# Patch-token LayerNorm: centring moved from VectorE to ScalarE, gain moved to GpSimd, with the semaphores re-threaded

A Trainium2 kernel in raw Bass, reviewed for correctness before it was run.

## The reference

~~~python
import numpy as np
import jax
import jax.numpy as jnp
def _softmax(x, axis=-1):
    return jax.nn.softmax(x, axis=axis)
def _gelu(x):
    return jax.nn.gelu(x, approximate=True)
def _silu(x):
    return jax.nn.silu(x)
def _sigmoid(x):
    return jax.nn.sigmoid(x)
def _layernorm(x, axis=-1, eps=1e-05):
    m = jnp.mean(x, axis=axis, keepdims=True)
    v = jnp.var(x, axis=axis, keepdims=True)
    return (x - m) / jnp.sqrt(v + eps)
def _scatter_add(tgt, idx, src, axis=0):
    return tgt.at[idx].add(src)
def _segment_sum(src, seg, n):
    return jax.ops.segment_sum(src, seg, n)
kernel_name = 'mk_early_fusion_d1_tok_img512_r4_610bca'
def setup_inputs(seed: int=0):
    np.random.seed(seed)
    _w = jnp.asarray
    def _rec_inputs():
        import jax
        import jax.numpy as jnp
        _rk = jax.random.key(seed)
        x = -0.000356955 + 1 * jax.random.normal(jax.random.fold_in(_rk, 1), (64, 3, 96, 96), jnp.float32)
        txt = -3.85354e-11 + 0.999983 * jax.random.normal(jax.random.fold_in(_rk, 2), (64, 77, 128), jnp.float32)
        return (x, txt)
    x, txt = _rec_inputs()
    def _L0_tok_setup():
        import jax, jax.numpy as jnp
        import numpy as np
        P = 16
        SHIFT = P // 2
        EPS = 1e-05
        def _shift2d(img, dy, dx):
            H, W = (img.shape[2], img.shape[3])
            pad = ((0, 0), (0, 0), (max(dy, 0), max(-dy, 0)), (max(dx, 0), max(-dx, 0)))
            z = jnp.pad(img, pad)
            return z[:, :, max(-dy, 0):max(-dy, 0) + H, max(-dx, 0):max(-dx, 0) + W]
        def _patchify(img):
            B, C, H, W = img.shape
            nH, nW = (H // P, W // P)
            t = img.reshape(B, C, nH, P, nW, P).transpose(0, 2, 4, 1, 3, 5)
            return t.reshape(B, nH * nW, C * P * P)
        key = jax.random.key(seed)
        ks = jax.random.split(key, 8)
        B, C, H, Wd = (128, 3, 224, 224)
        embed_dim = 128
        d_main = embed_dim // 2
        d_shift = embed_dim // 8
        fan_in = C * P * P
        std = 0.02
        x = jax.random.normal(ks[0], (B, C, H, Wd), dtype=jnp.float32)
        W_main = jax.random.normal(ks[1], (d_main, fan_in), dtype=jnp.float32) * std
        b_main = jnp.zeros((d_main,), dtype=jnp.float32)
        W_sx = jax.random.normal(ks[2], (d_shift, fan_in), dtype=jnp.float32) * std
        b_sx = jnp.zeros((d_shift,), dtype=jnp.float32)
        W_sy = jax.random.normal(ks[3], (d_shift, fan_in), dtype=jnp.float32) * std
        b_sy = jnp.zeros((d_shift,), dtype=jnp.float32)
        ln_g = jnp.ones((embed_dim,), dtype=jnp.float32)
        ln_b = jnp.zeros((embed_dim,), dtype=jnp.float32)
        return {'x': x, 'W_main': W_main, 'b_main': b_main, 'W_sx': W_sx, 'b_sx': b_sx, 'W_sy': W_sy, 'b_sy': b_sy, 'ln_g': ln_g, 'ln_b': ln_b}
    _L0_tok_all = _L0_tok_setup()
    _L0_tok_in = {k: v for k, v in _L0_tok_all.items() if k in ('W_main', 'b_main', 'W_sx', 'b_sx', 'W_sy', 'b_sy', 'ln_g', 'ln_b')}
    del _L0_tok_all
    def _L0_attn_setup():
        import jax, jax.numpy as jnp
        import numpy as np
        HEADS = 8
        DIM_HEAD = 64
        key = jax.random.key(seed)
        ks = jax.random.split(key, 4)
        B, S, D = (4, 512, 128)
        inner = HEADS * DIM_HEAD
        hidden_states = jax.random.normal(ks[0], (B, S, D), dtype=jnp.float32)
        Wq = jax.random.normal(ks[1], (D, inner), dtype=jnp.float32) / np.sqrt(D)
        Wkv = jax.random.normal(ks[2], (D, 2 * inner), dtype=jnp.float32) / np.sqrt(D)
        Wo = jax.random.normal(ks[3], (inner, D), dtype=jnp.float32) / np.sqrt(inner)
        bo = jnp.zeros((D,), dtype=jnp.float32)
        return {'hidden_states': hidden_states, 'Wq': Wq, 'Wkv': Wkv, 'Wo': Wo, 'bo': bo}
    _L0_attn_all = _L0_attn_setup()
    _L0_attn_in = {k: v for k, v in _L0_attn_all.items() if k in ('Wq', 'Wkv', 'Wo', 'bo')}
    del _L0_attn_all
    def _L0_ffn_setup():
        import jax, jax.numpy as jnp
        import numpy as np
        D_MODEL = 128
        D_FF = 128
        N_EXPERTS = 16
        TOP_K = 3
        BATCH, SEQ = (1, 512)
        def _swiglu(combined):
            gate, up = jnp.split(combined, 2, axis=-1)
            return jax.nn.silu(gate) * up
        key = jax.random.key(seed)
        ks = jax.random.split(key, 6)
        x = jax.random.normal(ks[0], (BATCH, SEQ, D_MODEL), dtype=jnp.float32)
        gate_w = 0.01 * jax.random.normal(ks[1], (N_EXPERTS, D_MODEL), dtype=jnp.float32)
        expert_bias = jnp.zeros((N_EXPERTS,), dtype=jnp.float32)
        shared_gate_up = 0.02 * jax.random.normal(ks[2], (2 * D_FF, D_MODEL), dtype=jnp.float32)
        shared_down = 0.02 * jax.random.normal(ks[3], (D_MODEL, D_FF), dtype=jnp.float32)
        expert_gate_up = 0.02 * jax.random.normal(ks[4], (N_EXPERTS, 2 * D_FF, D_MODEL), dtype=jnp.float32)
        expert_down = 0.02 * jax.random.normal(ks[5], (N_EXPERTS, D_MODEL, D_FF), dtype=jnp.float32)
        return {'x': x, 'gate_w': gate_w, 'expert_bias': expert_bias, 'shared_gate_up': shared_gate_up, 'shared_down': shared_down, 'expert_gate_up': expert_gate_up, 'expert_down': expert_down}
    _L0_ffn_all = _L0_ffn_setup()
    _L0_ffn_in = {k: v for k, v in _L0_ffn_all.items() if k in ('gate_w', 'expert_bias', 'shared_gate_up', 'shared_down', 'expert_gate_up', 'expert_down')}
    del _L0_ffn_all
    return {'x': x, 'txt': txt, 'L0_tok_W_main': _L0_tok_in['W_main'], 'L0_tok_b_main': _L0_tok_in['b_main'], 'L0_tok_W_sx': _L0_tok_in['W_sx'], 'L0_tok_b_sx': _L0_tok_in['b_sx'], 'L0_tok_W_sy': _L0_tok_in['W_sy'], 'L0_tok_b_sy': _L0_tok_in['b_sy'], 'L0_tok_ln_g': _L0_tok_in['ln_g'], 'L0_tok_ln_b': _L0_tok_in['ln_b'], 'L0_attn_Wq': _L0_attn_in['Wq'], 'L0_attn_Wkv': _L0_attn_in['Wkv'], 'L0_attn_Wo': _L0_attn_in['Wo'], 'L0_attn_bo': _L0_attn_in['bo'], 'L0_ffn_gate_w': _L0_ffn_in['gate_w'], 'L0_ffn_expert_bias': _L0_ffn_in['expert_bias'], 'L0_ffn_shared_gate_up': _L0_ffn_in['shared_gate_up'], 'L0_ffn_shared_down': _L0_ffn_in['shared_down'], 'L0_ffn_expert_gate_up': _L0_ffn_in['expert_gate_up'], 'L0_ffn_expert_down': _L0_ffn_in['expert_down']}
def reference(x, txt, L0_tok_W_main, L0_tok_b_main, L0_tok_W_sx, L0_tok_b_sx, L0_tok_W_sy, L0_tok_b_sy, L0_tok_ln_g, L0_tok_ln_b, L0_attn_Wq, L0_attn_Wkv, L0_attn_Wo, L0_attn_bo, L0_ffn_gate_w, L0_ffn_expert_bias, L0_ffn_shared_gate_up, L0_ffn_shared_down, L0_ffn_expert_gate_up, L0_ffn_expert_down):
    import jax
    import jax.numpy as jnp
    def _L0_tok_ref(x, W_main, b_main, W_sx, b_sx, W_sy, b_sy, ln_g, ln_b):
        import jax, jax.numpy as jnp
        import numpy as np
        P = 16
        SHIFT = P // 2
        EPS = 1e-05
        def _shift2d(img, dy, dx):
            H, W = (img.shape[2], img.shape[3])
            pad = ((0, 0), (0, 0), (max(dy, 0), max(-dy, 0)), (max(dx, 0), max(-dx, 0)))
            z = jnp.pad(img, pad)
            return z[:, :, max(-dy, 0):max(-dy, 0) + H, max(-dx, 0):max(-dx, 0) + W]
        def _patchify(img):
            B, C, H, W = img.shape
            nH, nW = (H // P, W // P)
            t = img.reshape(B, C, nH, P, nW, P).transpose(0, 2, 4, 1, 3, 5)
            return t.reshape(B, nH * nW, C * P * P)
        def proj(img, W, b):
            return jnp.einsum('bnf,of->bno', _patchify(img), W) + b
        main = proj(x, W_main, b_main)
        xl = proj(_shift2d(x, 0, -SHIFT), W_sx, b_sx)
        xr = proj(_shift2d(x, 0, SHIFT), W_sx, b_sx)
        yu = proj(_shift2d(x, -SHIFT, 0), W_sy, b_sy)
        yd = proj(_shift2d(x, SHIFT, 0), W_sy, b_sy)
        tok = jnp.concatenate([main, xl, xr, yu, yd], axis=-1)
        mu = jnp.mean(tok, axis=-1, keepdims=True)
        var = jnp.mean(jnp.square(tok - mu), axis=-1, keepdims=True)
        return (tok - mu) * jax.lax.rsqrt(var + EPS) * ln_g + ln_b
    def _L0_attn_ref(hidden_states, Wq, Wkv, Wo, bo):
        import jax, jax.numpy as jnp
        import numpy as np
        HEADS = 8
        DIM_HEAD = 64
        B, S, D = hidden_states.shape
        H, dh = (HEADS, DIM_HEAD)
        q = hidden_states @ Wq
        kv = hidden_states @ Wkv
        k, v = jnp.split(kv, 2, axis=-1)
        q = q.reshape(B, S, H, dh)
        k = k.reshape(B, S, H, dh)
        v = v.reshape(B, S, H, dh)
        scale = (1.0 / jnp.sqrt(jnp.float32(dh))).astype(jnp.bfloat16).astype(jnp.float32)
        scores = jnp.einsum('bqhd,bkhd->bhqk', q * scale, k).astype(jnp.bfloat16)
        probs = jax.nn.softmax(scores, axis=-1)
        out = jnp.einsum('bhqk,bkhd->bqhd', probs.astype(jnp.float32), v)
        out = out.astype(jnp.bfloat16)
        out = out.reshape(B, S, H * dh).astype(jnp.float32)
        return out @ Wo + bo
    def _L0_ffn_ref(x, gate_w, expert_bias, shared_gate_up, shared_down, expert_gate_up, expert_down):
        import jax, jax.numpy as jnp
        import numpy as np
        D_MODEL = 128
        D_FF = 128
        N_EXPERTS = 16
        TOP_K = 3
        BATCH, SEQ = (1, 512)
        def _swiglu(combined):
            gate, up = jnp.split(combined, 2, axis=-1)
            return jax.nn.silu(gate) * up
        B, S, D = x.shape
        xf = x.reshape(-1, D)
        shared_out = _swiglu(xf @ shared_gate_up.T) @ shared_down.T
        logits = xf @ gate_w.T
        affinity = jax.nn.sigmoid(logits)
        routing_scores = affinity + expert_bias
        _, sel = jax.lax.top_k(routing_scores, TOP_K)
        sel_aff = jnp.take_along_axis(affinity, sel, axis=1)
        gating = sel_aff / (sel_aff.sum(axis=-1, keepdims=True) + 1e-09)
        combined = jnp.einsum('td,efd->tef', xf, expert_gate_up)
        hidden = _swiglu(combined)
        expert_out = jnp.einsum('tef,edf->ted', hidden, expert_down)
        sel_out = jnp.take_along_axis(expert_out, sel[:, :, None], axis=1)
        routed_out = jnp.einsum('tk,tkd->td', gating, sel_out)
        out = shared_out + routed_out
        return out.reshape(B, S, D)
    h = _L0_tok_ref(x, L0_tok_W_main, L0_tok_b_main, L0_tok_W_sx, L0_tok_b_sx, L0_tok_W_sy, L0_tok_b_sy, L0_tok_ln_g, L0_tok_ln_b)
    h = jnp.concatenate([h, txt], axis=1)
    h = h + _L0_attn_ref(_layernorm(h, axis=-1), L0_attn_Wq, L0_attn_Wkv, L0_attn_Wo, L0_attn_bo)
    h = h + _L0_ffn_ref(_layernorm(h, axis=-1), L0_ffn_gate_w, L0_ffn_expert_bias, L0_ffn_shared_gate_up, L0_ffn_shared_down, L0_ffn_expert_gate_up, L0_ffn_expert_down)
    return h
_drawn_inputs = setup_inputs
def setup_inputs(seed=0):
    import zlib
    import numpy as np
    out = dict(_drawn_inputs(seed))
    spreads = {'L0_tok_b_main': (0.0, 0.1),
     'L0_tok_b_sx': (0.0, 0.1),
     'L0_tok_b_sy': (0.0, 0.1),
     'L0_tok_ln_g': (1.0, 0.2),
     'L0_tok_ln_b': (0.0, 0.1),
     'L0_attn_bo': (0.0, 0.1),
     'L0_ffn_expert_bias': (0.0, 0.8)}
    factors = {'L0_ffn_gate_w': 8.0,
     'L0_ffn_shared_gate_up': 8.0,
     'L0_ffn_shared_down': 8.0,
     'L0_ffn_expert_gate_up': 8.0,
     'L0_ffn_expert_down': 8.0}
    for name, (base, spread) in spreads.items():
        noise = np.random.default_rng([zlib.crc32(name.encode()), seed]).standard_normal(out[name].shape)
        drawn = base * np.exp(spread * noise) if base else spread * noise
        out[name] = jnp.asarray(drawn.astype(out[name].dtype))
    for name, factor in factors.items():
        out[name] = (out[name] * factor).astype(out[name].dtype)
    return out
~~~

## The kernel before

This version passed the check below.

Parts that the change does not touch are left out, as marked.

~~~python
from contextlib import ExitStack
import numpy as np
import concourse.bass as bass
from concourse import mybir
FP32 = mybir.dt.float32
FP32R = mybir.dt.float32r
BF16 = mybir.dt.bfloat16
U32 = mybir.dt.uint32
I32 = mybir.dt.int32
ALU = mybir.AluOpType
ACT = mybir.ActivationFunctionType
AX = mybir.AxisListType
B = 64
SIDE = 6
IMG = SIDE * SIDE
TXT = 77
T = IMG + TXT
D = 128
H, DH = 8, 64
NC = H * DH // 128
NE, TOPK, F = 16, 3, 128
OCT = 8
NOCT = B // OCT
GRP = 4
GT = GRP * T
NKC = 6
OI = OCT * IMG
XB = 4
PAIR = 2 * IMG
NPAIR = OCT // 2
TP = T + 1
TR = 256
CAP = B * T + TR
ROW = D + 4 * TOPK
IDS, ALSO, GATES, DESTS = (slice(D + i * TOPK, D + (i + 1) * TOPK) for i in range(4))
TWICE = slice(D, D + 2 * TOPK)
FACTS = slice(D + 2 * TOPK, ROW)
PAYS = 2 * OCT
TB = TR // 2
NTILE = -(-((B * T * TOPK + NE * (TB - 1)) // TB) // 2)
SAME = -(-(B * T * TOPK - NE * TB) // TR)
EARLY_B = 48
FULL = (EARLY_B * T * TOPK - NE * (TR - 1)) // TR
NLATE = 2 * (NTILE - FULL)
NPOS = FULL + NLATE
SEG = 2 * NE
RT = 12
RW = 6
AHEAD = 3
NROUND = -(-NTILE // RT)
YR = 4
NGRP = B // GRP
EVERY = 5
ROUTE_AT, RANK_AT, PLACE_AT, SEND_AT, PADS_AT = 1, 4, 5, 6, 24
FULL_READ = {EARLY_B + 8: (("table", 2),), EARLY_B + 11: (("table", 5),), EARLY_B + 14: (("tab_done", 2),)}
FULL_AT = {EARLY_B + 7 + i: part for i, part in enumerate(((0,), (1, 2), (3, 4), (), (5, 6), (7, 8), (), (9, 10), (11,)))}
LATE = 10
READ_AT = {1: (("pos_read", NGRP),), 2: (("table", LATE + 2),), 3: (("table", LATE + 8),), 4: (("table", LATE + 10), ("tab_done", 4))}
LATE_AT = {6: (0,), 9: (1,), 10: (2,), 11: (3,), 12: (4,), 14: (5,), 15: (6,), 16: (7,), 19: (8,), 20: (9,), 21: (10,)}
PLACED = {4 * q + 10: q for q in range(NGRP - 3)}
PLACED.update({B - 3: NGRP - 3, B: NGRP - 2})
ROUTE = {7: ((0,), (1,), (2,), (), (3,), ()), 8: ((4,), (5,), (6,), (), (), ()), 9: ((7,), (8,), (9,), (), (10,), (11,))}
PLACE = ((0,), (1,), (2,), (), (3,), ())
ROUTE_SOON = {7: ROUTE[7], 8: ((4,), (5,), (6,), (), (7,), (8,)), 9: ((), (), (), (), (9, 10), (11,))}
ROUTE_LAST = {7: ((0,), (1,), (2,), (3,), (4,), (5,)), 8: ((6,), (7,), (8,), (9,), (10,), (11,))}
PLACE_LAST = ((), (0,), (), (1,), (2,), (3,))
SENDS = [3 * max(0, min(n - 9, 48)) + 4 * max(0, min(n - 57, 7)) for n in range(B + 1)] + [B * TOPK - 12]
NY = B * T * TOPK
SPREAD = (slice(0, 112), slice(112, T))
EPS = 1e-5
QSCALE = 0.125
def build(nc, x, txt, w_feat, tok_bias, tok_gb, wq, wkv, wo, bo, gate_w, e_bias, w_ffn, out):
    ctx = ExitStack()
    with ctx:
        def sb(name, shape, dt=FP32):
            return ctx.enter_context(nc.sbuf_tensor(name, shape, dt))
        def sem(name):
            return ctx.enter_context(nc.semaphore(name))
        bank = [ctx.enter_context(nc.psum_tensor(f"bank{i}", [128, 512], FP32)) for i in range(6)]
        both = ctx.enter_context(nc.psum_tensor("bank67", [128, 2, 512], FP32))
# ... lines 81 to 121 left out
        ximg = [over_x2t(i * NKC * OI, NKC, OI) for i in range(XB)]
        z_all = sb("z_all", [128, 4, OI])
        zm = [z_all[:, i, :] for i in range(2)]
        zs = [z_all[:, 2 + i, :] for i in range(2)]
        xs_all = sb("xs_all", [128, RT * 2 * ROW + 2 * NPOS])
        over_xs = [xs_all[:, i * NPAIR * D:(i + 1) * NPAIR * D].rearrange("p (t d) -> p t d", t=NPAIR) for i in range(4)]
        tpre, tnorm = over_xs[0:2], over_xs[2:4]
        tb_col = sb("tb_col", [128, 1])
        tstat = sb("tstat", [128, NPAIR, 6])
        tmv = [sb(f"tmv{i}", [128, NPAIR, 2]) for i in range(2)]
        tve = [sb(f"tve{i}", [128, NPAIR]) for i in range(2)]
        trs = [sb(f"trs{i}", [128, NPAIR]) for i in range(2)]
        st1, st2 = sb("st1", [128, OCT, 6]), sb("st2", [128, 2, 6])
        mv1, mv2 = sb("mv1", [128, OCT, 2]), sb("mv2", [128, 2, 2])
        mean1 = sb("mean1", [128, B])
        rs1, rs2 = sb("rs1", [128, B]), sb("rs2", [128, 2])
        ve1, ve2 = sb("ve1", [128, B]), sb("ve2", [128, 2])
        xn = [sb(f"xn{i}", [128, D]) for i in range(2)]
        xt = [sb(f"xt{i}", [128, 2, GT], FP32R) for i in range(2)]
        qt = [sb(f"qt{i}", [128, NC, GT]) for i in range(2)]
        kt = [sb(f"kt{i}", [128, NC, GT]) for i in range(2)]
        vf = [sb(f"vf{i}", [128, H, DH + 1]) for i in range(4)]
        vr = [sb(f"vr{i}", [128, H, DH]) for i in range(4)]
        v3 = [sb(f"v3_{i}", [128, H, DH], BF16) for i in range(4)]
        def top_half(a):
# ... lines 147 to 196 left out
        sge = [sb(f"sge{i}", [128, TR]) for i in range(2)]
        hide = [sb(f"hide{i}", [128, TR]) for i in range(2)]
        yg = [x2t[:, i * GRP * TOPK * D:(i + 1) * GRP * TOPK * D].rearrange("p (b k d) -> p b k d", b=GRP, k=TOPK) for i in range(YR)]
        tab = xs_all[0:1, RT * 2 * ROW:RT * 2 * ROW + 2 * NPOS].bitcast(I32).rearrange("p (a n) -> p a n", a=2)
        sg = [qt[0][:, i, :] for i in range(2)]
        hid = [qt[1][:, i, :] for i in range(2)]
        xs_dram = nc.dram_tensor("dispatched", (NE * CAP + TR, ROW), FP32, kind="Internal").ap()
        y_dram = nc.dram_tensor("expert_rows", (NY, D), FP32, kind="Internal").ap()
        S = {}
        for name in (
            "x_in0 x_in1 x_in2 x_in3 wz_in tok_in attn_in ffn_in txt_in txt_in2 img_in0 img_in1 out_done "
            "rows_set pt_zero zs_zero ones_set id_zero id_set s1_zero s1_set iota_set iota_f "
            "z_done zs_copied zsum_done zm_copied tok_done tok_stat tok_mv tok_ve tok_rs tok_g tok_mul tok_norm "
            "st1_raw st1_done mean1_done ve1_done rs1_done xn_ready xt_done xt_copied qa_done qb_done q_copied k_copied "
            "v_done v1_done vr_done v_ready half_max "
            "s_done s_copied max_done mx2_done sub_done exp_done pt_done pt_copied av_done rec_done o_ready ot_done ot_copied "
            "y_done hb_done h_done st2_raw st2_done ve2_done rs2_done xn2_ready x2_done x2_copied lg_done lg_copied "
            "w_split xl_copied tri_zero tri_set pad_set dump_out route place chosen_done prefix_done pos_read slots_done gates_set dest_set "
            "merge table used_set tcol_done tend_done trow_done tab_done pads_out "
            "etab_done found_done gd_done t1_done xe_copied gu_done silu_e hid_e dn_done y_copied "
            "sgu_done silu_done hid_done sdn_done sh_added y01_done comb_done "
        ).split():
            S[name] = sem(name)
        for i in range(PAYS // GRP):
            S[f"sent{i}"] = sem(f"sent{i}")
# ... lines 222 to 229 left out
        def after(eng, name, n, plus=1):
            if isinstance(n, int) and n + plus <= 0:
                return
            eng.wait_ge(S[name], n + plus)
        def after_all(eng, const, *waits):
            held = [(S[name], n + plus if isinstance(n, int) else eng.to_reg(n + plus)) for name, n, plus in waits
                    if not isinstance(n, int) or n + plus > 0]
# ... lines 237 to 276 left out
        def image_rows(eng, o, i):
            after(eng, "tok_norm", o)
            for e in range(2):
                eng.dma_start(h[0:IMG, bass.ds(o * OCT + e, NPAIR, step=2), :],
                              tnorm[i][e * IMG:(e + 1) * IMG, :, :]).then_inc(S[f"img_in{i}"], 16)
        @block.sync
        def _(sp):
            sp.dma_start(wz[:, :, :], w_feat).then_inc(S["wz_in"], 16)
            sp.dma_start(tb_col[:, :], tok_bias).then_inc(S["tok_in"], 16)
            sp.dma_start(tgb[:, :, :], tok_gb.partition_broadcast(128)).then_inc(S["tok_in"], 16)
            sp.dma_start(wqkv_stage[:, 0:H * DH], wq).then_inc(S["attn_in"], 16)
            sp.dma_start(wqkv_stage[:, H * DH:], wkv).then_inc(S["attn_in"], 16)
# ... lines 289 to 345 left out
        def _(pool):
            for m in (ident, ident16):
                nc.gpsimd.memset(m[:, :], 0.0).then_inc(S["id_zero"], 1)
            nc.gpsimd.memset(s1[:, :], 0.0).then_inc(S["s1_zero"], 1)
            nc.gpsimd.memset(half[:, :], -0.5).then_inc(S["ones_set"], 1)
            for i in range(4):
                nc.gpsimd.memset(vf[i][:, :, DH:DH + 1], 1.0).then_inc(S["ones_set"], 1)
            for i in range(2):
                nc.gpsimd.memset(zs[i][:, :], 0.0).then_inc(S["zs_zero"], 1)
            pool.wait_ge(S["id_zero"], 2)
            for m in (ident, ident16):
                nc.gpsimd.affine_select(out=m[:, :], in_=m[:, :], compare_op=ALU.not_equal, fill=1.0, base=0,
                                        pattern=[[-1, 128]], channel_multiplier=1).then_inc(S["id_set"], 1)
            pool.wait_ge(S["s1_zero"], 1)
            for first, off in ((80, 80), (64, -16)):
                v = s1[:, first:first + 48].rearrange("p (a c) -> p a c", c=16)[:, 0:3:2, :]
# ... lines 362 to 377 left out
            nc.gpsimd.memset(pad[:, FACTS], 0.0).then_inc(S["pad_set"], 1)
            pool.wait_ge(S["tri_zero"], 8)
            nc.gpsimd.affine_select(out=tri16[:, :], in_=all16[:, :], compare_op=ALU.is_gt, fill=0.0, base=0,
                                    pattern=[[1, 128]], channel_multiplier=-1).then_inc(S["tri_set"], 1)
# ... lines 382 to 384 left out
            for first, value in ((0, -float(TR)), (NE, -float(TR)), (NE - 1, float(TR))):
                if first != 0:
                    pool.wait_ge(S["tri_set"], 4 if first == NE else 5)
                nc.gpsimd.affine_select(out=jump_pair[:, :], in_=jump_pair[:, :], compare_op=ALU.not_equal, fill=value, base=first,
                                        pattern=[[-1, SEG]], channel_multiplier=1).then_inc(S["tri_set"], 1)
# ... lines 390 to 395 left out
            for i, (base, value) in enumerate(((0, -1.0), (NE, -1.0), (-1, 1.0), (NE - 1, 1.0))):
                pool.wait_ge(S["tri_set"], 9 + i)
                nc.gpsimd.affine_select(out=jump_used[:, :], in_=jump_used[:, :], compare_op=ALU.not_equal, fill=value, base=base,
                                        pattern=[[-1, SEG]], channel_multiplier=1).then_inc(S["tri_set"], 1)
            pool.wait_ge(S["iota_set"], 4)
            nc.gpsimd.tensor_copy(iota[:, :], iota_i[:, :]).then_inc(S["iota_f"], 1)
            nc.gpsimd.tensor_copy(iota_t[:, :], iota_ti[:, :]).then_inc(S["iota_f"], 1)
# ... lines 403 to 407 left out
            nc.gpsimd.memset(sloti[:, :, :, :], NE * CAP + TR).then_inc(S["rows_set"], 1)
            pool.wait_ge(S["tok_in"], 32)
            pool.wait_ge(S["ones_set"], 5)
            def first_eps(o):
                after(pool, "st1_done", o)
                nc.gpsimd.tensor_scalar(ve1[0:T, o * OCT:(o + 1) * OCT], mv1[0:T, :, 1], EPS, None, ALU.add).then_inc(S["ve1_done"], 1)
            def first_pow(o):
                after(pool, "ve1_done", o)
                nc.gpsimd.tensor_tensor(rs1[0:T, o * OCT:(o + 1) * OCT], ve1[0:T, o * OCT:(o + 1) * OCT], half[0:T, :],
                                        ALU.pow).then_inc(S["rs1_done"], 1)
            def patch_scale(o, i):
                after(pool, "tok_mv", o)
                after(pool, "tok_g", o, -1)
                nc.gpsimd.tensor_scalar(tve[i][0:PAIR, :], tmv[i][0:PAIR, :, 1], EPS, None, ALU.add).then_inc(S["tok_ve"], 1)
                after(pool, "tok_ve", o)
                nc.gpsimd.tensor_tensor(trs[i][0:PAIR, :], tve[i][0:PAIR, :], half[0:PAIR, 0:NPAIR], ALU.pow).then_inc(S["tok_rs"], 1)
            def patch_shift(o, i):
                after(pool, "tok_mul", o)
                if o >= 2:
                    pool.wait_ge(S[f"img_in{i}"], (o // 2) * 32)
                nc.gpsimd.tensor_tensor(tnorm[i][0:PAIR, :, :], tpre[i][0:PAIR, :, :],
                                        tgb[0:PAIR, 1:2, :].to_broadcast([PAIR, NPAIR, D]), ALU.add).then_inc(S["tok_norm"], 1)
            for o in range(NOCT - 2):
                patch_scale(o, o % 2)
                if o >= 1:
                    patch_shift(o - 1, (o - 1) % 2)
                if o >= 3:
                    first_eps(o - 3)
                if o == 3:
                    first_pow(0)
            patch_shift(NOCT - 3, (NOCT - 3) % 2)
            first_eps(NOCT - 5)
            def image_rest(o, k):
                if o == -1 and k in (1, 3):
# ... lines 442 to 445 left out
                elif o == 0 and k in (2, 4):
                    first_eps(NOCT - 3 + k // 2)
            pool.wait_ge(S["attn_in"], 96)
            pool.wait_ge(S["rows_set"], 2)
            pool.wait_ge(S["iota_f"], 6)
            def step(o, k):
                n = o * OCT + k
# ... lines 453 to 459 left out
                if ok(n - 2):
                    after_all(pool, ("ones_set", 5), ("st2_done", n - 2, 1))
                    nc.gpsimd.tensor_scalar(ve2[0:T, k % 2:k % 2 + 1], mv2[0:T, k % 2, 1:2], EPS, None, ALU.add).then_inc(S["ve2_done"], 1)
                    after(pool, "ve2_done", n - 2)
                    nc.gpsimd.tensor_tensor(rs2[0:T, k % 2:k % 2 + 1], ve2[0:T, k % 2:k % 2 + 1], half[0:T, 0:1], ALU.pow).then_inc(S["rs2_done"], 1)
# ... lines 465 to 506 left out
            def first_two(g, i):
                wait_y(pool, g, i)
                nc.gpsimd.tensor_tensor(yg[i][0:T, :, 0, :], yg[i][0:T, :, 0, :], yg[i][0:T, :, 1, :], ALU.add).then_inc(S["y01_done"], 1)
            ring(pool, first_two)
        @block.tensor
        def _(pe):
# ... lines 513 to 515 left out
            def features(o):
                pe.wait_ge(S[f"x_in{o % XB}"], o // XB * 16 + 16)
                after(pe, "zm_copied", o, 1 - 4)
                for c in range(NKC):
                    m = nc.tensor.matmul(bank[o % 4][:, 0:OI], wz[:, c, :], ximg[o % XB][:, c, :], start=(c == 0), stop=(c == NKC - 1))
                m.then_inc(S["z_done"], 1)
            def shifted(o):
                after(pe, "zs_copied", o)
                nc.tensor.matmul(bank[o % 4][:, 0:OI], s1[:, :], zs[o % 2][:, :], start=False, stop=True,
                                 skip_group_check=True).then_inc(S["zsum_done"], 1)
            def tokens(o):
                after(pe, "zm_copied", o)
                after(pe, "tok_g", o, -1)
                for t in range(NPAIR):
                    m = nc.tensor.transpose(bank[4 + o % 2][0:PAIR, t * D:(t + 1) * D], zm[o % 2][:, t * PAIR:(t + 1) * PAIR], ident[:, :])
                m.then_inc(S["tok_done"], 1)
            features(0)
            features(1)
            for o in range(NOCT):
                shifted(o)
                tokens(o)
                if o + 2 < NOCT:
                    features(o + 2)
            pe.wait_ge(S["attn_in"], 96)
            pe.wait_ge(S["w_split"], 4)
            pe.wait_ge(S["ffn_in"], 16)
            PARTS = ((0, 0), (0, 1), (1, 0))
            def project_t(dst, at, xg):
                for j, (a, b) in enumerate(PARTS):
                    m = nc.tensor.matmul(dst, wqkv[:, a, at:at + 128], xg[:, b, :], start=(j == 0), stop=(j == 2))
                return m
            pe.wait_ge(S["zm_copied"], NOCT)
            pe.wait_ge(S["ones_set"], 5)
            def ranks(of, q):
                def rank(lhs, e, n_e, first, copies, start, stop):
# ... lines 551 to 582 left out
            def step(o, k):
# ... lines 584 to 645 left out
                    m.then_inc(S["av_done"], 1)
                if ok(n - 3):
                    after(pe, "xn2_ready", n - 3)
                    after(pe, "k_copied", min(n + 4, B - 1))
                    after(pe, "x2_copied", n - 4)
                    nc.tensor.transpose(bank[2][:, 0:T], pay[0:T, (n - 3) % PAYS, 0:D], ident[0:T, 0:T]).then_inc(S["x2_done"], 1)
                if ok(n + 1):
                    gs, ks = ((k + 1) // GRP) % 2, (k + 1) % GRP
                    after(pe, "q_copied", n + 1, GRP - ks)
                    after(pe, "k_copied", n + 1, GRP - ks)
                    after(pe, "s_copied", n + 1, 0)
                    if n == -1:
                        pe.wait_ge(S["tok_g"], NOCT)
                        pe.wait_ge(S["pt_zero"], 5)
                    after(pe, "h_done", n - 2)
                    if placing(o, k) is not None:
                        after(pe, "pos_read", placing(o, k))
                    for name, count in FULL_READ.get(n, ()):
                        pe.wait_ge(S[name], count)
                    for c in range(NC):
                        for e in range(2):
                            half_p = slice(e * DH, (e + 1) * DH)
                            m = nc.tensor.matmul(bank[3 + e][0:T, c * T:(c + 1) * T], qt[gs][half_p, c, ks * T:(ks + 1) * T],
                                                 kt[gs][half_p, c, ks * T:(ks + 1) * T], start=True, stop=True)
                    m.then_inc(S["s_done"], 1)
# ... lines 671 to 738 left out
        def _(act):
# ... lines 740 to 743 left out
            def shifts(o):
# ... lines 745 to 749 left out
                                     grid(z[64:96, 0:OI])[:, :, :, 0:SIDE - 1], ACT.Copy)
                nc.scalar.activation(grid(zs[i][32:64, :])[:, :, 1:SIDE, :],
                                     grid(z[96:128, 0:OI])[:, :, 0:SIDE - 1, :], ACT.Copy)
                nc.scalar.activation(grid(zs[i][64:96, :])[:, :, :, 0:SIDE - 1],
                                     grid(z[64:96, 0:OI])[:, :, :, 1:SIDE], ACT.Copy)
                nc.scalar.activation(grid(zs[i][96:128, :])[:, :, 0:SIDE - 1, :],
                                     grid(z[96:128, 0:OI])[:, :, 1:SIDE, :], ACT.Copy).then_inc(S["zs_copied"], 1)
            def biased(o):
                after(act, "zsum_done", o)
                after(act, "tok_done", o, -1)
                nc.scalar.activation(zm[o % 2][:, :], bank[o % 4][:, 0:OI], ACT.Identity, bias=tb_col[:, 0:1]).then_inc(S["zm_copied"], 1)
            def scaled(o):
                i = o % 2
                after(act, "tok_g", o)
                after(act, "tok_rs", o)
                for t in range(NPAIR):
                    m = nc.scalar.activation(tpre[i][0:PAIR, t, :], tpre[i][0:PAIR, t, :], ACT.Copy, scale=trs[i][0:PAIR, t:t + 1])
                m.then_inc(S["tok_mul"], 1)
            for o in range(NOCT):
                shifts(o)
                biased(o)
                if o >= 2:
                    scaled(o - 2)
            def tanh(m):
                after(act, "lg_done", m)
                nc.scalar.activation(afft[0:T, m // GRP % 2, m % GRP, :], bank[0][0:T, 128:128 + NE],
                                     ACT.Tanh, scale=0.5).then_inc(S["lg_copied"], 1)
            def step(o, k):
                n = o * OCT + k
# ... lines 779 to 783 left out
                if ok(n - 2):
                    after(act, "ot_done", n - 2)
                    nc.scalar.activation(ot[k % 2][:, :, :], bank[7][:, :].bitcast(BF16)[:, 0:NC * TP].rearrange("p (c t) -> p c t", t=TP)[:, :, 0:T],
                                         ACT.Copy).then_inc(S["ot_copied"], 1)
                if ok(n - 1):
                    after(act, "pt_done", n - 1)
                    nc.scalar.activation(pt[(k - 1) % 2][0:T, :, 0:TP],
                                         bank[5][0:T, :].bitcast(BF16).rearrange("p (h t) -> p h t", h=H)[:, :, 0:TP],
                                         ACT.Copy).then_inc(S["pt_copied"], 1)
                if ok(n + 4):
                    after(act, "qa_done", n + 4)
                    nc.scalar.activation(qt[1 - g][:, kk, :], bank[1][:, 0:GT], ACT.Copy, scale=QSCALE).then_inc(S["q_copied"], 1)
                if ok(n):
                    after(act, "max_done", n)
                    nc.scalar.activation(mx2[k % 2][0:T, :, :], mx[k % 2][0:T, :].unsqueeze(2).to_broadcast([T, H, 2]),
                                         ACT.Copy).then_inc(S["mx2_done"], 1)
                if ok(n + 4):
                    after(act, "qb_done", n + 4)
                    nc.scalar.activation(kt[1 - g][:, kk, :], bank[2][:, 0:GT], ACT.Copy).then_inc(S["k_copied"], 1)
                if ok(n + 8):
                    after(act, "xt_done", n + 8)
                    nc.scalar.activation(xt[g][:, 0, kk * T:(kk + 1) * T], bank[0][:, 0:T], ACT.Copy).then_inc(S["xt_copied"], 1)
                if o == -1 and k in (3, 4):
                    scaled(NOCT - 5 + k)
                if ok(n + 1):
                    after(act, "v_done", n + 1)
                    nc.scalar.activation(vf[(k + 1) % 4][0:T, :, 0:DH], bank[1][0:T, :].rearrange("p (h d) -> p h d", h=H), ACT.Copy).then_inc(S["v1_done"], 1)
                if ok(n - 3):
                    after(act, "x2_done", n - 3)
                    nc.scalar.activation(x2t[:, bass.ds((n - 3) * T, T)], bank[2][:, 0:T], ACT.Copy).then_inc(S["x2_copied"], 1)
                if ok(n):
                    after(act, "sub_done", n)
# ... lines 816 to 836 left out
            def tile(t):
# ... lines 838 to 840 left out
                if ok(t, NTILE):
                    after(act, "t1_done", t)
                    after(act, "gu_done", t, -1)
                    nc.scalar.activation(xe[i][:, :], bank[i][:, 0:TR], ACT.Copy).then_inc(S["xe_copied"], 1)
                if ok(t - 1, NTILE):
                    after(act, "gu_done", t - 1)
# ... lines 847 to 862 left out
        def _(dve):
# ... lines 864 to 877 left out
                    m = nc.vector.bn_aggr(mv1[0:T, b, :], st1[0:T, b, :])
                m.then_inc(S["st1_done"], 1)
                after(dve, "st1_done", o)
                nc.vector.tensor_copy(mean1[0:T, bass.ds(o * OCT, OCT)], mv1[0:T, :, 0]).then_inc(S["mean1_done"], 1)
            def token_stats(o):
                tok = bank[4 + o % 2]
                after(dve, "tok_done", o)
                after(dve, "tok_ve", o, -1)
                for t in range(NPAIR):
                    m = nc.vector.bn_stats(tstat[0:PAIR, t, :], tok[0:PAIR, t * D:(t + 1) * D])
                m.then_inc(S["tok_stat"], 1)
            def centred(o):
                i, tok = o % 2, bank[4 + o % 2]
                after(dve, "tok_stat", o)
                for t in range(NPAIR):
                    m = nc.vector.bn_aggr(tmv[i][0:PAIR, t, :], tstat[0:PAIR, t, :])
                m.then_inc(S["tok_mv"], 1)
                after(dve, "tok_mv", o)
                after(dve, "tok_norm", o, -1)
                for t in range(NPAIR):
                    m = nc.vector.scalar_tensor_tensor(tpre[i][0:PAIR, t, :], tok[0:PAIR, t * D:(t + 1) * D], tmv[i][0:PAIR, t, 0:1],
                                                       tgb[0:PAIR, 0, :], ALU.subtract, ALU.mult)
                m.then_inc(S["tok_g"], 1)
            for o in range(NOCT - 2):
                token_stats(o)
                centred(o)
                if o == 0:
                    dve.wait_ge(S["attn_in"], 96)
                    nc.vector.tensor_copy(wqkv[:, 0, :], wqkv_stage).then_inc(S["w_split"], 1)
                    nc.vector.tensor_copy(wo_r[:, 0, :], wo_stage).then_inc(S["w_split"], 1)
                    dve.wait_ge(S["w_split"], 2)
                    nc.vector.tensor_tensor(wo_r[:, 1, :], wo_stage, wo_r[:, 0, :].bitcast(FP32), ALU.subtract).then_inc(S["w_split"], 1)
                    nc.vector.tensor_tensor(wqkv[:, 1, :], wqkv_stage, wqkv[:, 0, :].bitcast(FP32), ALU.subtract).then_inc(S["w_split"], 1)
                if o == 2:
                    dve.wait_ge(S["txt_in"], 32)
# ... lines 913 to 915 left out
                nc.vector.memset(s16[i][:, :, T:TP], 0.0).then_inc(S["pt_zero"], 1)
            dve.wait_ge(S["rows_set"], 2)
            dve.wait_ge(S["pt_zero"], 4)
            dve.wait_ge(S["iota_f"], 6)
            def image_rest(o, k):
                if o == -1 and k in (0, 2):
                    token_stats(NOCT - 2 + k // 2)
                elif o == -1 and k in (1, 3):
                    centred(NOCT - 2 + k // 2)
                elif o == -1 and k in (4, 5):
                    first_stats(NOCT - 8 + k, k % 2)
                    if k == 5:
                        nc.vector.memset(bank[5][:, :], 0.0).then_inc(S["pt_zero"], 1)
                elif o == 0 and k in (2, 4):
                    first_stats(NOCT - 3 + k // 2, k // 2 - 1)
            def per_choice(a):
                return a[0:T].unsqueeze(2).to_broadcast([T, GRP, TOPK, NE])
            def slots(q):
                return slice(q * GRP % PAYS, q * GRP % PAYS + GRP)
            def route(q, i, part):
                def done(parts):
                    after(dve, "route", q * 11, parts)
                if part == 0:
                    after(dve, "lg_copied", (q + 1) * GRP, 0)
                    m = nc.vector.tensor_scalar(aff[0:T, :, :], afft[0:T, i, :, :], 0.5, 0.5, ALU.mult, ALU.add)
# ... lines 941 to 977 left out
                else:
                    done(11)
                    nc.vector.tensor_tensor(pay[0:T, slots(q), GATES], sel[0:T, :, :],
                                            gsum[0:T, :].unsqueeze(2).to_broadcast([T, GRP, TOPK]), ALU.mult).then_inc(S["gates_set"], 1)
                    return
                m.then_inc(S["route"], 1)
            def place(q, i, part, of=bank[4]):
                def done(parts):
                    after(dve, "place", q * 3, parts)
                if part == 0:
                    after(dve, "prefix_done", q)
                    nc.vector.tensor_tensor(pos[0:T, :, :], of[0:T, 0:GRP * NE].rearrange("p (b e) -> p b e", b=GRP),
                                            cnt[0:T, :].unsqueeze(1).to_broadcast([T, GRP, NE]), ALU.add).then_inc(S["place"], 1)
                    done(1)
                    nc.vector.tensor_tensor(cnt[0:T, :], of[0:T, GRP * NE:(GRP + 1) * NE], cnt[0:T, :], ALU.add).then_inc(S["pos_read"], 1)
                elif part == 1:
                    nc.vector.tensor_tensor(ohx[0:T], oh[0:T], per_choice(pos), ALU.mult).then_inc(S["place"], 1)
                elif part == 2:
                    done(2)
# ... lines 997 to 1014 left out
            def shared_product(g, i, up_bank):
                after(dve, "silu_done", g)
                nc.vector.tensor_tensor(hid[i], up_bank[:, 0:GT], sg[i], ALU.mult).then_inc(S["hid_done"], 1)
            def shared_add(g, src):
                after(dve, "sdn_done", g)
                nc.vector.tensor_tensor(grp(h, g), src[0:T, :].rearrange("p (b d) -> p b d", b=GRP), grp(h, g),
                                        ALU.add).then_inc(S["sh_added"], 1)
            def full_table(part):
                if part == 0:
                    nc.vector.tensor_tensor(nrow[:, :], cnt[0:1, :], base0[:, :], ALU.subtract).then_inc(S["table"], 1)
                elif part == 2:
                    dve.wait_ge(S["tcol_done"], 1)
# ... lines 1027 to 1033 left out
                elif part == 6:
                    dve.wait_ge(S["tend_done"], 1)
                    nc.vector.tensor_scalar(last[0:NE, :], bank[4][0:NE, 1:2], 0.5, None, ALU.mult).then_inc(S["table"], 1)
                    nc.vector.tensor_scalar(jump[0:NE, :], full[:, :], -float(TR), float(CAP), ALU.mult, ALU.add).then_inc(S["table"], 1)
                elif part == 7:
                    dve.wait_ge(S["table"], 6)
                    nc.vector.tensor_scalar(begun_full[:, :], iota_t[0:NE, 0:FULL], last[0:NE, :], None, ALU.is_ge).then_inc(S["table"], 1)
                    nc.vector.tensor_tensor(left[:, :], full[:, :], last[0:NE, :], ALU.subtract).then_inc(S["table"], 1)
                elif part == 8:
                    dve.wait_ge(S["table"], 8)
                    nc.vector.tensor_scalar(left[:, :], left[:, :], float(FULL), 0.0, ALU.add, ALU.max).then_inc(S["table"], 1)
                elif part == 10:
# ... lines 1046 to 1048 left out
                    nc.vector.scalar_tensor_tensor(tab[:, 1, 0:FULL], iota_t[0:1, 0:FULL], float(TR), bank[4][0:1, 96:96 + FULL],
                                                   ALU.mult, ALU.add).then_inc(S["tab_done"], 1)
                    dve.wait_ge(S["table"], 9)
                    nc.vector.tensor_tensor(left[:, :], left[:, :], full[:, :], ALU.min).then_inc(S["table"], 1)
                elif part == 11:
                    dve.wait_ge(S["table"], LATE)
                    nc.vector.tensor_scalar(used[:, :], left[:, :], float(TR), None, ALU.mult).then_inc(S["used_set"], 1)
            def step(o, k):
                n = o * OCT + k
                kk, g, i = k % GRP, (k // GRP) % 2, k % 2
                if ok(n + 8):
# ... lines 1060 to 1063 left out
                    nc.vector.tensor_scalar(xn[i][0:T, :], row(n + 8), mean1[0:T, bass.ds(n + 8, 1)], rs1[0:T, bass.ds(n + 8, 1)],
                                            ALU.subtract, ALU.mult).then_inc(S["xn_ready"], 1)
                if ok(n):
                    after(dve, "s_copied", n)
                    nc.vector.tensor_tensor(mh[0:T, :, :], s16[i][0:T, :, 0:TP // 2], s16[i][0:T, :, T - TP // 2:T],
                                            ALU.max).then_inc(S["half_max"], 1)
                if ok(n - 3):
                    after(dve, "rs2_done", n - 3)
                    reuse(dve, n - 3)
                    nc.vector.tensor_scalar(pay[0:T, (n - 3) % PAYS, 0:D], row(n - 3),
                                            mv2[0:T, 1 - i, 0:1], rs2[0:T, 1 - i:2 - i], ALU.subtract, ALU.mult).then_inc(S["xn2_ready"], 1)
                if ok(n):
                    after(dve, "half_max", n)
                    nc.vector.reduce_max(mx[i][0:T, :], mh[0:T, :, :], AX.X).then_inc(S["max_done"], 1)
                    after_all(dve, ("txt_in", 32), ("vr_done", n, 1))
                    nc.vector.tensor_tensor(v3[k % 4][0:T, :, :], vr[k % 4][0:T, :, :], v2[k % 4], ALU.subtract).then_inc(S["v_ready"], 1)
                    pairs = s16[i][0:T, :, :].rearrange("p h (c two) -> p h c two", two=2)
                    after(dve, "mx2_done", n)
                    nc.vector.tensor_tensor(pairs, pairs, mx2[i][0:T, :, :].unsqueeze(2).to_broadcast([T, H, TP // 2, 2]),
                                            ALU.subtract).then_inc(S["sub_done"], 1)
                routing(o, k, 0)
                for part in FULL_AT.get(n, ()):
# ... lines 1086 to 1095 left out
                if ok(n + 8):
                    after(dve, "xt_copied", n + 8)
                    at = slice(kk * T, (kk + 1) * T)
                    nc.vector.tensor_tensor(xt[g][:, 1, at], bank[0][:, 0:T], xt[g][:, 0, at].bitcast(FP32),
                                            ALU.subtract).then_inc(S["xl_copied"], 1)
                if ok(n - 2):
                    after_all(dve, ("txt_in", 32), ("st2_raw", n - 2, 1), ("ve2_done", n - 2, -1))
# ... lines 1103 to 1105 left out
                if ok(n - 1):
# ... lines 1107 to 1111 left out
                    nc.vector.tensor_tensor(o16[1 - i][0:T, :].rearrange("p (a h d) -> p a h d", a=2, h=4), heads[:, :, :, 0:DH],
                                            r4.unsqueeze(3).to_broadcast([T, 2, 4, DH]), ALU.mult).then_inc(S["o_ready"], 1)
                routing(o, k, 4)
                if ok(n + 1):
                    after(dve, "v1_done", n + 1)
                    nc.vector.tensor_tensor(vr[(k + 1) % 4][0:T, :, :], bank[1][0:T, :].rearrange("p (h d) -> p h d", h=H),
                                            v1[(k + 1) % 4][:, :, 0:DH], ALU.subtract).then_inc(S["vr_done"], 1)
                routing(o, k, 5)
            steps(step)
            def late_table(part):
                b = bank[7]
                if part == 0:
                    dve.wait_ge(S["pos_read"], NGRP)
                    nc.vector.tensor_copy(pad_at[:, :], cnt[0:1, :]).then_inc(S["tab_done"], 1)
                    nc.vector.tensor_tensor(nrow[:, :], cnt[0:1, :], base0[:, :], ALU.subtract).then_inc(S["table"], 1)
                elif part == 2:
                    dve.wait_ge(S["tcol_done"], 2)
                    dve.wait_ge(S["used_set"], 1)
                    nc.vector.scalar_tensor_tensor(nblk_i[:, :], b[0:NE, 0:1], TB - 1.0, used[:, :], ALU.add, ALU.subtract).then_inc(S["table"], 1)
                    dve.wait_ge(S["table"], LATE + 2)
                    nc.vector.tensor_single_scalar(nblk_i[:, :], nblk_i[:, :], TB.bit_length() - 1, ALU.logical_shift_right).then_inc(S["table"], 1)
# ... lines 1133 to 1210 left out
def kernel(x, txt, L0_tok_W_main, L0_tok_b_main, L0_tok_W_sx, L0_tok_b_sx, L0_tok_W_sy, L0_tok_b_sy, L0_tok_ln_g,
# ... lines 1212 to 1243 left out
    for name, a in arrays.items():
        a = np.ascontiguousarray(a)
        feeds[f"in_{name}"] = a
        args.append(nc.dram_tensor(f"in_{name}", a.shape, mybir.dt.from_np(a.dtype), kind="ExternalInput").ap())
    out = nc.dram_tensor("out_h", (B, T, D), FP32, kind="ExternalOutput").ap()
# ... lines 1249 to 1252 left out
~~~

## The change

The patch-token LayerNorm should take less VectorE time. VectorE now computes only the statistics, and GpSimd derives `trs` (the reciprocal deviation) and `tnb` (minus mean times `trs`). ScalarE then normalises straight out of PSUM with one `ACT.Identity` per tile, using pointer scale and bias. GpSimd applies gain and shift in two steps, and `tok_mul` replaces `tok_g` as the signal that token banks 4 and 5 are free.

~~~diff
--- before.py
+++ after.py
@@ -130,8 +130,9 @@
         tstat = sb("tstat", [128, NPAIR, 6])
         tmv = [sb(f"tmv{i}", [128, NPAIR, 2]) for i in range(2)]
         tve = [sb(f"tve{i}", [128, NPAIR]) for i in range(2)]
         trs = [sb(f"trs{i}", [128, NPAIR]) for i in range(2)]
+        tnm, tnb = ([sb(f"{name}{i}", [128, NPAIR]) for i in range(2)] for name in ("tnm", "tnb"))
         st1, st2 = sb("st1", [128, OCT, 6]), sb("st2", [128, 2, 6])
         mv1, mv2 = sb("mv1", [128, OCT, 2]), sb("mv2", [128, 2, 2])
         mean1 = sb("mean1", [128, B])
         rs1, rs2 = sb("rs1", [128, B]), sb("rs2", [128, 2])
@@ -205,9 +206,9 @@
         S = {}
         for name in (
             "x_in0 x_in1 x_in2 x_in3 wz_in tok_in attn_in ffn_in txt_in txt_in2 img_in0 img_in1 out_done "
             "rows_set pt_zero zs_zero ones_set id_zero id_set s1_zero s1_set iota_set iota_f "
-            "z_done zs_copied zsum_done zm_copied tok_done tok_stat tok_mv tok_ve tok_rs tok_g tok_mul tok_norm "
+            "z_done zs_copied zsum_done zm_copied tok_done tok_stat tok_mv tok_ve tok_rs tok_nm tok_nb tok_mul tok_gain tok_norm "
             "st1_raw st1_done mean1_done ve1_done rs1_done xn_ready xt_done xt_copied qa_done qb_done q_copied k_copied "
             "v_done v1_done vr_done v_ready half_max "
             "s_done s_copied max_done mx2_done sub_done exp_done pt_done pt_copied av_done rec_done o_ready ot_done ot_copied "
             "y_done hb_done h_done st2_raw st2_done ve2_done rs2_done xn2_ready x2_done x2_copied lg_done lg_copied "
@@ -416,17 +417,23 @@
                 nc.gpsimd.tensor_tensor(rs1[0:T, o * OCT:(o + 1) * OCT], ve1[0:T, o * OCT:(o + 1) * OCT], half[0:T, :],
                                         ALU.pow).then_inc(S["rs1_done"], 1)
             def patch_scale(o, i):
                 after(pool, "tok_mv", o)
-                after(pool, "tok_g", o, -1)
+                after(pool, "tok_mul", o, -1)
                 nc.gpsimd.tensor_scalar(tve[i][0:PAIR, :], tmv[i][0:PAIR, :, 1], EPS, None, ALU.add).then_inc(S["tok_ve"], 1)
                 after(pool, "tok_ve", o)
                 nc.gpsimd.tensor_tensor(trs[i][0:PAIR, :], tve[i][0:PAIR, :], half[0:PAIR, 0:NPAIR], ALU.pow).then_inc(S["tok_rs"], 1)
+                nc.gpsimd.tensor_scalar(tnm[i][0:PAIR, :], tmv[i][0:PAIR, :, 0], -1.0, None, ALU.mult).then_inc(S["tok_nm"], 1)
+                after_all(pool, ("ones_set", 5), ("tok_rs", o, 1), ("tok_nm", o, 1))
+                nc.gpsimd.tensor_tensor(tnb[i][0:PAIR, :], tnm[i][0:PAIR, :], trs[i][0:PAIR, :], ALU.mult).then_inc(S["tok_nb"], 1)
             def patch_shift(o, i):
                 after(pool, "tok_mul", o)
                 if o >= 2:
                     pool.wait_ge(S[f"img_in{i}"], (o // 2) * 32)
                 nc.gpsimd.tensor_tensor(tnorm[i][0:PAIR, :, :], tpre[i][0:PAIR, :, :],
+                                        tgb[0:PAIR, 0:1, :].to_broadcast([PAIR, NPAIR, D]), ALU.mult).then_inc(S["tok_gain"], 1)
+                after(pool, "tok_gain", o)
+                nc.gpsimd.tensor_tensor(tnorm[i][0:PAIR, :, :], tnorm[i][0:PAIR, :, :],
                                         tgb[0:PAIR, 1:2, :].to_broadcast([PAIR, NPAIR, D]), ALU.add).then_inc(S["tok_norm"], 1)
             for o in range(NOCT - 2):
                 patch_scale(o, o % 2)
                 if o >= 1:
@@ -524,9 +531,9 @@
                 nc.tensor.matmul(bank[o % 4][:, 0:OI], s1[:, :], zs[o % 2][:, :], start=False, stop=True,
                                  skip_group_check=True).then_inc(S["zsum_done"], 1)
             def tokens(o):
                 after(pe, "zm_copied", o)
-                after(pe, "tok_g", o, -1)
+                after(pe, "tok_mul", o, -1)
                 for t in range(NPAIR):
                     m = nc.tensor.transpose(bank[4 + o % 2][0:PAIR, t * D:(t + 1) * D], zm[o % 2][:, t * PAIR:(t + 1) * PAIR], ident[:, :])
                 m.then_inc(S["tok_done"], 1)
             features(0)
@@ -654,9 +661,9 @@
                     after(pe, "q_copied", n + 1, GRP - ks)
                     after(pe, "k_copied", n + 1, GRP - ks)
                     after(pe, "s_copied", n + 1, 0)
                     if n == -1:
-                        pe.wait_ge(S["tok_g"], NOCT)
+                        pe.wait_ge(S["tok_mul"], NOCT)
                         pe.wait_ge(S["pt_zero"], 5)
                     after(pe, "h_done", n - 2)
                     if placing(o, k) is not None:
                         after(pe, "pos_read", placing(o, k))
@@ -758,13 +765,14 @@
                 after(act, "zsum_done", o)
                 after(act, "tok_done", o, -1)
                 nc.scalar.activation(zm[o % 2][:, :], bank[o % 4][:, 0:OI], ACT.Identity, bias=tb_col[:, 0:1]).then_inc(S["zm_copied"], 1)
             def scaled(o):
-                i = o % 2
-                after(act, "tok_g", o)
-                after(act, "tok_rs", o)
+                i, tok = o % 2, bank[4 + o % 2]
+                after(act, "tok_nb", o)
+                after(act, "tok_norm", o, -1)
                 for t in range(NPAIR):
-                    m = nc.scalar.activation(tpre[i][0:PAIR, t, :], tpre[i][0:PAIR, t, :], ACT.Copy, scale=trs[i][0:PAIR, t:t + 1])
+                    m = nc.scalar.activation(tpre[i][0:PAIR, t, :], tok[0:PAIR, t * D:(t + 1) * D], ACT.Identity,
+                                             bias=tnb[i][0:PAIR, t:t + 1], scale=trs[i][0:PAIR, t:t + 1])
                 m.then_inc(S["tok_mul"], 1)
             for o in range(NOCT):
                 shifts(o)
                 biased(o)
@@ -886,19 +894,14 @@
                 for t in range(NPAIR):
                     m = nc.vector.bn_stats(tstat[0:PAIR, t, :], tok[0:PAIR, t * D:(t + 1) * D])
                 m.then_inc(S["tok_stat"], 1)
             def centred(o):
-                i, tok = o % 2, bank[4 + o % 2]
+                i = o % 2
                 after(dve, "tok_stat", o)
+                after(dve, "tok_nm", o, -1)
                 for t in range(NPAIR):
                     m = nc.vector.bn_aggr(tmv[i][0:PAIR, t, :], tstat[0:PAIR, t, :])
                 m.then_inc(S["tok_mv"], 1)
-                after(dve, "tok_mv", o)
-                after(dve, "tok_norm", o, -1)
-                for t in range(NPAIR):
-                    m = nc.vector.scalar_tensor_tensor(tpre[i][0:PAIR, t, :], tok[0:PAIR, t * D:(t + 1) * D], tmv[i][0:PAIR, t, 0:1],
-                                                       tgb[0:PAIR, 0, :], ALU.subtract, ALU.mult)
-                m.then_inc(S["tok_g"], 1)
             for o in range(NOCT - 2):
                 token_stats(o)
                 centred(o)
                 if o == 0:
@@ -924,8 +927,9 @@
                     centred(NOCT - 2 + k // 2)
                 elif o == -1 and k in (4, 5):
                     first_stats(NOCT - 8 + k, k % 2)
                     if k == 5:
+                        dve.wait_ge(S["tok_mul"], NOCT)
                         nc.vector.memset(bank[5][:, :], 0.0).then_inc(S["pt_zero"], 1)
                 elif o == 0 and k in (2, 4):
                     first_stats(NOCT - 3 + k // 2, k // 2 - 1)
             def per_choice(a):
~~~

## The check

The check is the build for the chip, then a run in the instruction-level simulator with its race detector on. The run must end, and the outputs must be finite and agree with the reference within bounds. The ways it can end:

A. it passes
B. a data race: two accesses to the same memory (SBUF, PSUM or DRAM) that nothing orders, a PSUM bank conflict among them
C. a semaphore race: a wait that different increments can meet, or an increment or clear that is not ordered with a wait and can change what the wait sees
D. deadlock or hang: instructions wait on each other for ever, whether the build finds the cycle, the simulator stops, or the run times out
E. NaN or inf turns up in an output or on the way
F. wrong values: finite, but they differ from the reference by more than the check allows
G. a read of memory that was never written or still holds another tile's data, or an access out of bounds
H. the build refuses the kernel: no space, an operand or instruction that the hardware rules do not allow, or a check of the builder such as low-precision accumulation
I. the chip stops the program with an error

## The review, before the run

**Token banks 4 and 5.** PE `tokens(o)` writes them, DVE `bn_stats` reads them, and ACT `scaled(o)` now reads them as well. ACT waits `tok_nb >= o+1`, which follows `tok_mv`, `tok_stat` and `tok_done`, so both the PE write and the DVE read are complete. PE rewrites after `after(pe, "tok_mul", o, -1)`, meaning `scaled(o-2)` has finished with that bank. The later users wait for all 8 increments: PE scores through `pe.wait_ge(S["tok_mul"], NOCT)`, and the bank 5 memset through the new DVE wait. Safe.

**`trs`, `tnb`, `tnm`, `tve`.** `patch_scale(o)` waits `tok_mul >= o-1`, so `scaled(o-2)` has consumed this parity of `trs` and `tnb`. That ACT call waited on `tok_nb`, which followed the waits on `tok_rs` and `tok_nm`, so the older Pool reads are finished too. The new product has an explicit wait on both of its inputs. Safe.

**`tmv`.** The GpSimd reads at o-2 are closed by `after(dve, "tok_nm", o, -1)`. The `tve` read is covered because Pool waited on `tok_ve` before it issued `tnm`. Safe.

**`tpre`, `tnorm`.** ACT waits `tok_norm >= o-1` before overwriting `tpre[i]`. Pool waits `tok_gain` before the in-place add, and the `img_in` wait still precedes the first write of `tnorm[i]`. The image DMA waits on `tok_norm`, which only the second Pool operation increments. Safe.

**Deadlock.** ACT runs `biased(o)` before `scaled(o-2)`. PE `tokens(o)` needs both, and on PE they need nothing later than `tokens(o-2)` and `shifted(o)`. In the tail, `scaled(6)` and `scaled(7)` run at o=-1, k=3 and 4. The DVE memset at k=5 waits for the eighth `tok_mul`. `scaled(7)` needs `centred(7)` at k=3, `patch_scale(7)` and `patch_shift(5)`, none of which depends on DVE at k=5. No cycle found.

**`tstat`, the place of least trust.** It is a single buffer, `[128, NPAIR, 6]`. `centred(o)` reads it with `bn_aggr`, and `token_stats(o+1)` overwrites it with `bn_stats`. The old `centred` then executed `after(dve, "tok_mv", o)`. That wait served the subtract, but it also proved the aggregation complete before the next overwrite. The change deletes it.

- After o=0, the `w_split >= 2` wait follows later DVE copies and so covers `bn_aggr(0)`.
- From o=2 the omitted lines probably call `first_stats`, whose own DVE waits would cover it.
- Between o=1 and o=2 no such block is visible. `token_stats(2)` waits `tok_done >= 3` and `tok_ve >= 1`. The first leads back through `tokens(2)` and `tok_mul >= 1` to `scaled(0)`, hence to `bn_aggr(0)`. The second also reaches only `tok_mv >= 1`. Neither implies `tok_mv >= 2`.

So the read of `tstat` by `bn_aggr(1)` and its overwrite by `bn_stats(2)` have only VectorE issue order between them. The Trainium skill's VectorE page says the drain does not make a same-engine read-after-write safe. It does not settle write-after-read, so the verdict depends on the detector. In `place`, `done(1)` sits between a read of `cnt` and its in-place update. The second operation does not read `pos`, so this suggests that such pairs need a wait.

**Operands and numerics.** Identity with pointer scale and bias is supported by the Trainium skill's ScalarE page. Shapes are `[72,1]` against `[72,128]`. `x*rs - mean*rs` costs a few fp32 roundings, with a small mean and no notable cancellation. Near ties in top-k carry a slight risk.

**Build.** No visible reference to the deleted `tok_g` remains. The new tensors carry 64 bytes of data per partition. The semaphore count rises by two.

Chances: A 39%, B 49%, C 1%, D 3%, E 1%, F 3%, G 1%, H 3%, I 0%.

Forecast: B

## The result

The version failed with a data race.

~~~text
RaceCondition: Single-core race (core 0)
WRITE(tstat) without proper synchronization with prior op READ(tstat) which is DVE instruction #19, but this WRITE is only synchronized with DVE instructions through #18.
Prior Instruction I-15897 : DVE BNStatsAggregate wait:S[tok_stat]>=2 out=[dt.float32@tmv1_set:[[8, 72], [1, 2]]] in=[dt.float32@tstat_set:[[24, 72], [1, 6]]] 
Current Instruction I-15903 : DVE BNStats wait:S[tok_ve]>=1 out=[dt.float32@tstat_set:[[24, 72], [1, 6]]] in=[dt.float32@bank4_set:[[512, 72], [1, 128]]] 
~~~

## The repair

A later version passed the same check. Against the failing version:

~~~diff
--- before.py
+++ after.py
@@ -884,19 +884,19 @@
                 after_all(dve, ("txt_in", 32), ("st1_raw", o, 1), ("ve1_done", o, 0), ("mean1_done", o, 0))
                 for b in range(OCT):
                     m = nc.vector.bn_aggr(mv1[0:T, b, :], st1[0:T, b, :])
                 m.then_inc(S["st1_done"], 1)
                 after(dve, "st1_done", o)
                 nc.vector.tensor_copy(mean1[0:T, bass.ds(o * OCT, OCT)], mv1[0:T, :, 0]).then_inc(S["mean1_done"], 1)
             def token_stats(o):
                 tok = bank[4 + o % 2]
                 after(dve, "tok_done", o)
-                after(dve, "tok_ve", o, -1)
+                after(dve, "tok_mv", o, 0)
                 for t in range(NPAIR):
                     m = nc.vector.bn_stats(tstat[0:PAIR, t, :], tok[0:PAIR, t * D:(t + 1) * D])
                 m.then_inc(S["tok_stat"], 1)
             def centred(o):
                 i = o % 2
                 after(dve, "tok_stat", o)
                 after(dve, "tok_nm", o, -1)
                 for t in range(NPAIR):
                     m = nc.vector.bn_aggr(tmv[i][0:PAIR, t, :], tstat[0:PAIR, t, :])
~~~

## Why

The fault is in how `tstat` is reused. It is one buffer, `tstat = sb("tstat", [128, NPAIR, 6])`, with no second copy for the other parity. `centred(o)` reads it with `bn_aggr`, and `token_stats(o + 1)` writes it again with `bn_stats`.

Before the change, `centred` ran `after(dve, "tok_mv", o)` straight after the aggregation. That line was there for the subtract that read `tmv`. It also made VectorE wait until its own `bn_aggr` calls were complete, and so protected the next overwrite of `tstat`. The change moved the subtract to ScalarE and deleted the wait with it. Nothing in the change replaced that second service.

The message fits one trip. `after` waits for `n + plus`.
- The prior instruction waits `S[tok_stat]>=2` and writes `tmv1`. `after(dve, "tok_stat", o)` gives 2 at o=1, and `tmv[i]` is `tmv1` there. It is in `centred(1)`.
- The current instruction waits `S[tok_ve]>=1` and reads `bank4`. `after(dve, "tok_ve", o, -1)` gives 1 at o=2, and `bank[4 + o % 2]` is bank 4. It is in `token_stats(2)`.

Each of these waits stands once before its four-step loop. The reported pair is therefore most likely the first `bn_aggr` and the first `bn_stats` of their loops.

The visible waits in front of `token_stats(2)` do not cover `bn_aggr(1)`:
- `tok_ve >= 1` is `patch_scale(0)`, which waited only for `tok_mv >= 1`.
- `tok_done >= 3` leads back through `tokens(2)` to `tok_mul >= 1`, so to `scaled(0)`, `tok_nb >= 1` and again `tok_mv >= 1`.
- VectorE's own `tok_stat >= 2` in `centred(1)` covers `bn_stats(1)`, which precedes `bn_aggr(1)`.

The last of these agrees with "only synchronized with DVE instructions through #18" against a read at #19. On that reading, #18 is the last `bn_stats` of o=1. The tool does not print that, and lines of the VectorE program before the loop are left out.

One trip earlier, o=0 runs `dve.wait_ge(S["w_split"], 2)` after `centred(0)`. That waits on copies issued after `bn_aggr(0)`, which explains why the report names o=2 and not o=1.

The repair has one changed line: `after(dve, "tok_ve", o, -1)` becomes `after(dve, "tok_mv", o, 0)` in `token_stats`. It waits for `tok_mv >= o`. `tok_mv` rises once per `centred`, on the last `bn_aggr`, so at o=2 it proves `centred(1)` complete. At o=0 the target is 0 and `after` returns. The increments come from earlier VectorE instructions, so the wait adds no cycle. It cures the ordering instead of hiding it, and the version with it passed.

The removed `tok_ve` wait kept `bn_aggr` from overwriting `tmv` before GpSimd had read its variances. It is redundant now. `after(dve, "tok_nm", o, -1)` in `centred` covers that, because `patch_scale` issues the `tnm` operation only after waiting for its `tok_ve`. Dropping it is not part of the cure.

The rest of the change (the gain on GpSimd, the ScalarE normalisation from PSUM, the `tok_mul` waits on PE, the memset wait) was left as it was by the repair and passed with it.

Not settled: whether later trips, such as o=6 to o=7, would also have been reported. Only one pair is printed, and lines that may contain other VectorE waits are left out.

## On a chip

Nothing shown settles harm on a chip: the Trainium skill's page "VectorE: DVE Perf Modes" reports measured stale data for a same-engine read-after-write with no semaphore, and this is a write-after-read. By the printed code, three other VectorE instructions stand between the read and the overwrite of each slice `tstat[0:PAIR, t, :]`, so harm looks unlikely, but this was not run on a chip.

## The review in hindsight

The review was right and named the exact pair: "the read of `tstat` by `bn_aggr(1)` and its overwrite by `bn_stats(2)` have only VectorE issue order between them". The deciding step was to ask what else the deleted `after(dve, "tok_mv", o)` had proved, beyond serving the subtract. It then followed `tok_done >= 3` and `tok_ve >= 1` back to `tok_mv >= 1`.

It also separated the trips correctly: the `w_split` wait covers o=0 to o=1, and no visible block covers o=1 to o=2. The run reported that trip.

Two small gaps remain. The list of waits omits VectorE's own `tok_stat >= 2` in `centred(1)`, which fits the tool's limit of #18. It stops just short of the aggregation, so the conclusion stands. The remark that later trips are probably covered by `first_stats` was marked as a guess and is still unconfirmed.

The open question was whether the detector counts a same-engine write-after-read. The review used `done(1)` in `place` as evidence, which was the right kind of clue, and the run confirmed it.

## What to carry to other kernels

When work moves to another engine and its waits are deleted, list every buffer each deleted wait protected, not only the operand it stood in front of. A wait placed for a read-after-write may also be the only proof that a single-buffered scratch tile is free again. In this run the race detector reported a write after a read although both were on VectorE, because no semaphore wait ordered them. For each reuse, work out the wait's number trip by trip and check that it reaches the last reader of the previous trip, since a neighbouring block can cover one trip and leave the next open.
